# A change to a kernel

A Trainium2 kernel in raw Bass. Each change is traced through the code before it is run; then its result is given, and at the end why.

## The inputs

The reference program's inputs, by name, type and shape:

~~~text
L0_attn_x: float32 [1, 8192, 512]
L0_attn_W_in: float32 [512, 1536]
L0_attn_b_in: float32 [1536]
L0_attn_short_w: float32 [1536, 3]
L0_attn_short_b: float32 [1536]
L0_attn_W1: float32 [3, 64]
L0_attn_b1: float32 [64]
L0_attn_f1: float32 [64]
L0_attn_W2: float32 [64, 64]
L0_attn_b2: float32 [64]
L0_attn_f2: float32 [64]
L0_attn_W3: float32 [64, 512]
L0_attn_b3: float32 [512]
L0_attn_filter_bias: float32 [512]
L0_attn_W_out: float32 [512, 512]
L0_attn_b_out: float32 [512]
L0_ffn_controller: float32 [512, 32, 4]
L0_ffn_f1: float32 [512, 32, 4, 32]
L0_ffn_bias: float32 [32, 4, 32]
L0_ffn_f2: float32 [32, 4, 32, 512]
~~~

## The kernel

This version passes the check below. Parts that the changes do not touch are left out, as marked.

~~~python
from contextlib import ExitStack
import concourse.bass as bass
import numpy as np
from concourse import mybir
ALU = mybir.AluOpType
ACT = mybir.ActivationFunctionType
AX = mybir.AxisListType
F32 = mybir.dt.float32
F32R = mybir.dt.float32r
ds = bass.ds
P = 128
L = 8192
D = 512
DT = D // P
# ... lines 15 to 24 left out
ES = 128
EF = 32
GT = 32
G = L // GT
NT = L // P
Q = ES // 4
EPS = 1e-5
AHEAD = 3
ONE = 1
# ... lines 34 to 65 left out
def pipelined(eng, count, body):
    def step(j, off):
        def at(lag):
            s, use = (off + lag) % 2, j + (off + lag) // 2
            return (s, use) if not isinstance(j, int) or 0 <= 2 * use + s < count else None
        body(at)
    for n in range(-4, 2):
        step(n // 2, n % 2)
    with eng.Fori(1, count // 2 - 2) as j:
        step(j, 0)
        step(j, 1)
    for n in range(count - 4, count + 1):
        step(n // 2, n % 2)
def front_tables(ctx, nc):
    def sb(name, shape, dt=F32):
        return ctx.enter_context(nc.sbuf_tensor("f_" + name, shape, dt))
    return {"fwd": sb("fwd", [P, 2, P]), "fwd_h": sb("fwd_h", [P, 2, 2 * N2]),
            "fwd_x": sb("fwd_x", [P, 2, N2]), "inv": sb("inv", [P, 2, 2, P]),
            "w_a": sb("w_a", [P, D], F32R), "w_b": sb("w_b", [HID + 3, D], F32R),
            "ones": [sb(f"ones_{n}", [P, 3 * N2], F32R) for n in ("high", "low")]}
def output_tables(ctx, nc):
    def sb(name, shape, dt=F32):
        return ctx.enter_context(nc.sbuf_tensor("t_" + name, shape, dt))
    return {"wout": [sb(f"wout_{n}", [P, DT, D], F32R) for n in ("high", "low")], "ctrl": sb("ctrl", [P, DT, ES]),
            "ident": sb("ident", [P, P]), "grow": sb("grow", [P, DT, P]), "grow_c": sb("grow_c", [P, DT, N2]),
            "fbias": sb("fbias", [P, DT]), "bout": sb("bout", [P, D]), "eps": sb("eps", [P, 1]),
            "idft": [sb(f"idft{s}", [P, 2, P]) for s in range(AHEAD)],
            "x0": [sb(f"x0{s}", [P, DT, P]) for s in range(AHEAD)], "x": [sb(f"x{s}", [P, D]) for s in range(AHEAD)]}
def front_phase(nc, sem, A, S, K, F):
# ... lines 95 to 98 left out
    with ExitStack() as ctx:
        def sb(name, shape, dt=F32):
            return ctx.enter_context(nc.sbuf_tensor("p_" + name, shape, dt))
        def ps(name, shape):
            return ctx.enter_context(nc.psum_tensor("p_" + name, shape, F32))
        ident = sb("ident", [P, P])
        win_s = [sb(f"win_{n}", [P, DT, 3 * D], F32R) for n in ("high", "low")]
# ... lines 106 to 110 left out
        shared, top = K, W * HC + 2 * J * D
        keep = sb("keep", [P, W, 2, N1 + 1])
        halo = [sb("halo0", [P, W, 2, N1])[:], shared[:, 0:W * HC].rearrange("p (w a n) -> p w a n", w=W, a=2)]
        vt = [shared[:, W * HC + s * J * D:W * HC + (s + 1) * J * D].rearrange("p (j d) -> p j d", j=J) for s in range(2)]
# ... lines 115 to 119 left out
        sout = [K[:, top + s * D:top + (s + 1) * D] for s in range(2)] + [sb(f"sout{s}", [P, D])[:] for s in range(2, NS)]
# ... lines 121 to 128 left out
        pz = [ps(f"ps{s}", [P, D]) for s in range(2)]
# ... lines 130 to 138 left out
        u_ps, t_ok, halo_ok, chain = (sem(f"p_{n}") for n in ("u_ps", "t_ok", "halo_ok", "chain"))
        v_ok, v_turned, vt_ok, s_ps, sout_ok = (sem(f"p_{n}") for n in ("v_ok", "v_turned", "vt_ok", "s_ps", "sout_ok"))
        arg_ps, arg2_ps, red_ok, red2_ok, h1_ok, h2_ok, f_chain, f_turned, ht_ok, h_ps, hs_ok = (
            sem(f"p_{n}") for n in ("arg_ps", "arg2_ps", "red_ok", "red2_ok", "h1_ok", "h2_ok", "f_chain", "f_turned",
                                    "ht_ok", "h_ps", "hs_ok"))
# ... lines 144 to 148 left out
        NW, NK, NF = 1, 6, 12
# ... lines 150 to 155 left out
        def at(x):
# ... lines 157 to 159 left out
        def _(sp):
# ... lines 161 to 174 left out
            def load_dft(i):
                if i >= 2:
                    sp.wait_ge(h_ps, ONE + i - 1)
# ... lines 178 to 180 left out
            for x in range(W):
                sp.dma_start(win[x], wd[:, :, at(x)]).then_inc(w_in[x], 16)
# ... lines 183 to 188 left out
            sp.dma_start(ident[:], A["ident"]).then_inc(consts, 16)
# ... lines 190 to 204 left out
            def load_filter_out():
                sp.wait_ge(x_low, ONE + NCH - 1)
                w3 = A["W3"].rearrange("h (a c) -> h a c", a=2)
                b3 = A["b3"].rearrange("(o a c) -> o a c", o=1, a=2).to_broadcast([3, 2, HC])
# ... lines 209 to 256 left out
        def _(pool):
            for g in range(1, NCH + 1):
                c = wide(g)
                pool.wait_ge(x_high, ONE + g + 1)
                if g >= 2:
                    pool.wait_ge(u_ps, ONE + (g - 1) * W)
                split_low(pool, xT_s[g % 2][1][:, :, c], xT[:, :, c], xT_s[g % 2][0][:, :, c]).then_inc(x_low, 1)
        @block.tensor
        def _(pe):
            def unit(g, x):
# ... lines 267 to 286 left out
                o.then_inc(u_ps, 1)
            def turn_v(m):
                pe.wait_ge(v_ok, ONE + m + 1)
                pe.wait_ge(vt_ok, ONE + m)
                for j in range(J):
                    o = pe.transpose(pv[:, j, :], t[2][m % 2][:, j * P:(j + 1) * P], ident[:])
                o.then_inc(v_turned, 1)
            def stage(i, x):
# ... lines 295 to 306 left out
                if x == STAGES - 1:
                    o.then_inc(h_ps, 1)
# ... lines 309 to 316 left out
            def filter_turn(i):
                pe.wait_ge(h2_ok, ONE + i + 1)
                pe.wait_ge(ht_ok, ONE + i)
                for b in range(2):
                    o = pe.transpose(pf[:, 1, b * P:(b + 1) * P], h2[:, b * P:(b + 1) * P], ident[:])
# ... lines 322 to 325 left out
            pe.wait_ge(f_in, ONE + 16 * NF)
# ... lines 327 to 342 left out
        def _(act):
            def high(g):
                c = wide(g)
                act.wait_ge(x_in, ONE + (g + 1) * 16)
                if g >= 2:
                    act.wait_ge(u_ps, ONE + (g - 1) * W)
# ... lines 349 to 355 left out
            def tap(i, x):
# ... lines 357 to 359 left out
                act.wait_ge(u_ps, ONE + W + n + 1)
                if m >= 2:
                    if r == 0:
                        act.wait_ge(x0_st[m % 2], ONE + m // 2 * 16)
                    elif r == 1:
# ... lines 365 to 367 left out
                if i == NCH - 1:
                    nc.scalar.activation(t[r][m % 2][:, HC:CH].rearrange("p (a n) -> p a n", a=2), keep[:, w, :, 1:N1 + 1],
                                         ACT.Identity, bias=tbias[:, w:w + 1], scale=taps[:, w, 2:3])
                c = wide(i + 1)
                nc.scalar.activation(t[r][m % 2][:, c], pu[(W + n) % 3][:, c], ACT.Identity, bias=tbias[:, w:w + 1],
# ... lines 373 to 391 left out
            def high_w(x):
                act.wait_ge(w_in[x], ONE + 16)
                split_high(nc.scalar.copy, win_s[0][:, :, at(x)], win[x]).then_inc(w_high, 1)
# ... lines 395 to 397 left out
            for x in range(W):
# ... lines 399 to 402 left out
                act.wait_ge(u_ps, ONE + x + 1)
                keep_halo(0, x)
            act.wait_ge(ready, ONE + 2)
            for i in range(NCH + 1):
# ... lines 407 to 411 left out
                for x in range(W):
# ... lines 413 to 425 left out
                    elif i >= 2 and x == 0:
# ... lines 427 to 430 left out
        def _(dve):
# ... lines 432 to 435 left out
            for x in range(W):
                dve.wait_ge(w_high, ONE + x + 1)
                split_low(dve, win_s[1][:, :, at(x)], win[x], win_s[0][:, :, at(x)]).then_inc(w_low, 1)
            dve.wait_ge(consts, ONE + 16 * NK)
            step = Steps(dve, bias_step)
            step(dve.tensor_tensor(tsum[:], taps[:, :, 0], taps[:, :, 1], ALU.add))
            step(dve.tensor_tensor(tsum[:], tsum[:], taps[:, :, 2], ALU.add))
            step(dve.tensor_tensor(tbias[:], bin_[:], tsum[:], ALU.mult))
            dve.tensor_tensor(tbias[:], tbias[:], sbias[:], ALU.add).then_inc(ready, 1)
            step(dve.tensor_scalar(nbin[:], bin_[:], -1.0, None, ALU.mult))
            dve.wait_ge(bias_step, ONE + 4)
            dve.tensor_copy(keep[:, :, :, 0],
                            nbin[:].rearrange("p (w a) -> p w a", a=1).to_broadcast([P, W, 2])).then_inc(ready, 1)
            dve.wait_ge(ready, ONE + 2)
            dve.wait_ge(f_in, ONE + 16 * NF)
# ... lines 451 to 455 left out
            def angles(i, n):
# ... lines 457 to 460 left out
                elif i:
# ... lines 462 to 464 left out
                step = Steps(dve, f_chain, (2 * i + n) * 6)
                step(dve.tensor_scalar(arg[:], pf[:, 0, :], par[:, b:b + 1], par[:, f:f + 1], ALU.add, ALU.mult))
                step(dve.tensor_scalar(turns[:], arg[:], float(1 / (2 * np.pi)), magic, ALU.mult, ALU.add))
                step(dve.tensor_scalar(turns[:], turns[:], magic, None, ALU.subtract))
                for c in (c1, c2, c3):
                    step(dve.scalar_tensor_tensor(arg[:], turns[:], -c, arg[:], ALU.mult, ALU.add))
                dve.tensor_scalar(red[:], arg[:], pi, -pi, ALU.min, ALU.max).then_inc((red_ok, red2_ok)[n], 1)
            def taps_add(i, x):
# ... lines 473 to 475 left out
                T, U, B = t[r][m % 2], pu[(W + n) % 3], halo_of(i)
                base = m * PER + 4 * r
                def add(c, src, tap):
                    to = T[:, c].rearrange("p (a n) -> p a n", n=N1)
                    return dve.scalar_tensor_tensor(to, src.rearrange("p (a n) -> p a n", n=N1) if len(src.shape) == 2 else src,
                                                    taps[:, w, tap:tap + 1], to, ALU.mult, ALU.add)
                dve.wait_ge(t_ok, ONE + n + 1)
                known = 2 * N1 if i == NCH - 1 else 3 * N1
                if i == NCH - 1:
                    add(slice(3 * N1, CH), keep[:, w, 0:1, 1:N1 + 1], 1).then_inc(saved_ok, 1)
                add(slice(0, N1), B[:, w, 1:2, :], 1).then_inc(chain, 1)
                if i + 1 < NCH:
                    dve.wait_ge(halo_ok, ONE + W + n + 1)
                add(slice(N1, N1 + known), U[:, 0:known], 1).then_inc(chain, 1)
# ... lines 490 to 492 left out
                add(slice(HC, CH), U[:, 0:HC], 0).then_inc(chain, 1)
                add(slice(0, HC), B[:, w, :, :], 0).then_inc(chain, 1)
            def gate(m):
                i, k, q = m // DT, m % DT, m % 2
                dve.wait_ge(chain, ONE + m * PER + 12)
                dve.scalar_tensor_tensor(t[2][q][:], t[2][q][:], damp_c[:, k, i:i + 1], t[1][q][:], ALU.mult, ALU.mult
                                         ).then_inc(chain, 1)
                dve.wait_ge(chain, ONE + m * PER + 13)
                dve.tensor_tensor(t[2][q][:], t[2][q][:], damp[:, k, :], ALU.mult).then_inc(v_ok, 1)
            def keep_ht(i):
                dve.wait_ge(f_turned, ONE + i + 1)
                if i >= 2:
                    dve.wait_ge(h_ps, ONE + i - 1)
                dve.tensor_copy(ht[i % 2][:].rearrange("p b h j -> p (b h j)"), pf[:, 1, :]).then_inc(ht_ok, 1)
            def keep_hs(i):
                dve.wait_ge(h_ps, ONE + i + 1)
                if i >= 2:
                    dve.wait_ge(hs_st[i % 2], ONE + i // 2 * 32)
                dve.tensor_copy(hs[i % 2][:], p_h[:].rearrange("p (j a) h -> p j a h", a=1).to_broadcast(
# ... lines 512 to 535 left out
def frequency_phase(nc, sem, A, S, F, O):
    PAIRS = SLOTS // 2
    NA, NH, NV, NG, NY, NT2, NZ = 4, 3, 4, 3, 3, 2, 3
    B = N2
    LAG = 2
    with ExitStack() as ctx:
        def sb(name, shape, dt=F32):
            return ctx.enter_context(nc.sbuf_tensor("q_" + name, shape, dt))
# ... lines 544 to 546 left out
        wout = sb("wout", [P, DT, D])
        av = [sb(f"av{s}", [P, 2, D]) for s in range(NA)]
# ... lines 549 to 551 left out
        v = [sb(f"v{s}", [P, 2, D]) for s in range(NV)]
        y = [sb(f"y{s}", [P, 2, D]) for s in range(NY)]
        y2 = [sb(f"y2{s}", [P, 2, D]) for s in range(NT2)]
        z = [sb(f"z{s}", [P, 2, D]) for s in range(NZ)]
        pv = [ps(f"pv{s}", [P, D]) for s in range(2)]
        ph = ps("ph", [P, 3, 2, B])
        pg = [ps(f"pg{r}", [P, D]) for r in range(NG)]
        pz = [ps(f"pz{s}", [P, D]) for s in range(2)]
        carried, tiles_in, w_in, w_high, w_low = (sem(f"q_{n}") for n in ("carried", "tiles_in", "w_in", "w_high", "w_low"))
        v_ps, v_ok, h_ps, h_high, h_ok, g_ps, g_used, y_ok, z_ps, z_ok = (sem(f"q_{n}") for n in (
            "v_ps", "v_ok", "h_ps", "h_high", "h_ok", "g_ps", "g_used", "y_ok", "z_ps", "z_ok"))
# ... lines 563 to 580 left out
        def _(sp):
            def load(p):
                s = p % NA
                if p >= NA:
                    sp.wait_ge(v_ps, ONE + 2 * (p - NA) + 2)
                    sp.wait_ge(h_ps, ONE + p - NA + 1)
# ... lines 587 to 608 left out
            for p in range(-2, PAIRS + LAG):
# ... lines 610 to 622 left out
                if p == PAIRS // 4:
# ... lines 624 to 627 left out
                    sp.dma_start(O["bout"][:], A["b_out"].rearrange("(a d) -> a d", a=1).to_broadcast([P, D])
                                 ).then_inc(carried, 16)
                    sp.dma_start(O["ctrl"][:], A["ffn_controller"].rearrange("(k p) e -> p k e", p=P)).then_inc(carried, 16)
                    sp.dma_start(O["ident"][:], A["ident"]).then_inc(carried, 16)
# ... lines 632 to 636 left out
        def _(pe):
# ... lines 638 to 647 left out
            def spectra(p):
# ... lines 649 to 652 left out
                for a in range(2):
                    m = pe.matmul(ph[:, 0:2, a, :], ah[s][:, a, :], fwd_h[:, 1 if 2 * p + a else 0, :], start=True, stop=True)
                    if p == 0:
                        m = pe.matmul(ph[:, 2, a, :], ah[s][:, a, :], fwd_x[:, a, :], start=True, stop=True)
                m.then_inc(h_ps, 1)
# ... lines 658 to 689 left out
        def _(act):
# ... lines 691 to 695 left out
            def keep_h(p):
                act.wait_ge(h_ps, ONE + p + 1)
# ... lines 698 to 700 left out
                split_high(nc.scalar.copy, h_a[p % NH][:, 0:n, :], ph[:, 0:n].rearrange("p r a b -> p r (a b)")
# ... lines 702 to 721 left out
        def _(pool):
            nc.gpsimd.memset(O["eps"][:], EPS)
            for p in range(PAIRS):
# ... lines 725 to 728 left out
                for r in range(2):
                    pool.wait_ge(g_used, ONE + 4 * p + 3 + r)
                    pool.tensor_tensor(y[p % NY][:, r, :], y[p % NY][:, r, :], y2[p % NT2][:, r, :],
                                       (ALU.subtract, ALU.add)[r]).then_inc(y_ok, 1)
        @block.vector
        def _(dve):
            def low_h(p):
                s, n = p % NH, blocks(p)
                dve.wait_ge(h_high, ONE + p + 1)
                split_low(dve, h_b[s][0:HID, 0:n, :], ph[0:HID, 0:n].rearrange("p r a b -> p r (a b)"),
                          h_a[s][0:HID, 0:n, :]).then_inc(h_ok, 1)
            def multiply(p):
# ... lines 741 to 745 left out
                for r, half, dst, to in products(p):
                    k = tile(p, r)
                    dve.wait_ge(g_ps, ONE + k + 1)
                    into = (y[p % NY] if dst is y else y2[p % NT2])[:, to, :]
                    dve.tensor_tensor(into, pg[k % NG][:], v[p % NV][:, half, :], ALU.mult).then_inc(g_used, 1)
# ... lines 751 to 755 left out
def output_phase(nc, sem, A, S, K, O):
    TILES = N2
    HALF = TILES // 2
    UG = 16
    UNITS = N1 // UG
    NZ, NR = 3, 6
    with ExitStack() as ctx:
        def sb(name, shape):
            return ctx.enter_context(nc.sbuf_tensor("o_" + name, shape, F32))
        def ps(name, shape):
            return ctx.enter_context(nc.psum_tensor("o_" + name, shape, F32))
        ctrl, ident, grow, grow_c, fbias, bout, eps, wout_s = (O[n] for n in (
            "ctrl", "ident", "grow", "grow_c", "fbias", "bout", "eps", "wout"))
        zin = [sb(f"zin{s}", [P, 2, D]) for s in range(NZ)]
        idft, x0 = O["idft"], O["x0"]
        res = O["x"] + [sb(f"res{s}", [P, D]) for s in range(AHEAD, NR)]
# ... lines 772 to 783 left out
        po = [ps(f"po{s}", [P, D]) for s in range(2)]
# ... lines 785 to 787 left out
        x_in, x1_st = ([sem(f"o_{n}{s}") for s in range(NR)] for n in ("x_in", "x1_st"))
        (c_ps, c_used, gate_ok, offs_ok, y1_ok, y_ok, x_sum, o_ps, res_ok, stats_ok, var_ok, std_ok, inv_ok, norm_ok,
         out_ok, x_turned, xT_ok, l_ps, l_ok, top_ok) = (sem(f"o_{n}") for n in (
             "c_ps", "c_used", "gate_ok", "offs_ok", "y1_ok", "y_ok", "x_sum", "o_ps", "res_ok", "stats_ok", "var_ok",
# ... lines 792 to 803 left out
        def _(sp):
# ... lines 805 to 807 left out
            def load_z(n):
                s = n % NZ
                if n >= NZ:
                    sp.wait_ge(c_ps, ONE + n - NZ + 1)
# ... lines 812 to 821 left out
            def load_x(n):
                s = n % NR
                if n >= NR:
                    sp.wait_ge(x1_st[s], ONE + n // NR * 16)
                    sp.wait_ge(x_turned, ONE + n - NR + 1)
                sp.dma_start(res[s][:], xd[n]).then_inc(x_in[s], 16)
            def store_x1(n):
                sp.wait_ge(out_ok, ONE + n + 1)
                sp.dma_start(x1d[n], res[n % NR][:]).then_inc(x1_st[n % NR], 16)
# ... lines 831 to 840 left out
            for s in range(NR):
                sp.wait_ge(x1_st[s], ONE + 16 * len(range(s, TILES, NR)))
        @block.gpsimd
        def _(pool):
            for n in range(TILES):
# ... lines 846 to 849 left out
                pool.tensor_tensor(gate[n % 2][:], x0[n % NZ][:], grow_c[:, :, n:n + 1].to_broadcast([P, DT, P]),
                                   ALU.mult).then_inc(gate_ok, 1)
                if n >= AHEAD:
                    pool.wait_ge(x_in[n % NR], ONE + (n // NR + (n % NR >= AHEAD)) * 16)
                pool.tensor_tensor(res[n % NR][:], res[n % NR][:], bout[:], ALU.add).then_inc(x_sum, 1)
        @block.tensor
        def _(pe):
            def conv(n):
# ... lines 858 to 865 left out
                m.then_inc(c_ps, 1)
# ... lines 867 to 874 left out
            def turn(n):
                pe.wait_ge(out_ok, ONE + n + 1)
                pe.wait_ge(xT_ok, ONE + n)
                for k in range(DT):
                    m = pe.transpose(px[:, k, :], res[n % NR][:, k * P:(k + 1) * P], ident[:])
# ... lines 880 to 887 left out
            for n in STEPS:
# ... lines 889 to 894 left out
                if 0 <= n - 2 < TILES:
                    turn(n - 2)
        @block.scalar
        def _(act):
# ... lines 899 to 907 left out
            def root(n):
                act.wait_ge(var_ok, ONE + n + 1)
                nc.scalar.activation(std[n % 2][:], mv[n % 2][:, 1:2], ACT.Sqrt, bias=eps[:]).then_inc(std_ok, 1)
            def finish(n):
                act.wait_ge(norm_ok, ONE + n + 1)
                nc.scalar.activation(res[n % NR][:], res[n % NR][:], ACT.Identity, bias=mv[n % 2][:, 3:4],
# ... lines 914 to 938 left out
        def _(dve):
            def gated(n):
                s = n % 2
                dve.wait_ge(c_ps, ONE + n + 1)
# ... lines 943 to 945 left out
                dve.tensor_tensor(y[s][:], pc[s][:], grow[:], ALU.mult).then_inc(c_used, 1)
                dve.wait_ge(c_used, ONE + n + 1)
                dve.wait_ge(gate_ok, ONE + n + 1)
                dve.tensor_tensor(y[s][:], y[s][:], gate[s][:], ALU.mult).then_inc(y1_ok, 1)
                dve.wait_ge(y1_ok, ONE + n + 1)
                dve.wait_ge(offs_ok, ONE + n + 1)
                dve.tensor_tensor(y[s][:], y[s][:], offs[s][:], ALU.add).then_inc(y_ok, 1)
            def scale(n):
# ... lines 954 to 957 left out
                dve.tensor_scalar(x[:, 3:4], x[:, 0:1], x[:, 2:3], -1.0, ALU.mult, ALU.mult).then_inc(norm_ok, 1)
            def moments(n):
                r = res[n % NR]
                dve.wait_ge(o_ps, ONE + n + 1)
                dve.wait_ge(x_sum, ONE + n + 1)
                dve.tensor_tensor(r[:], po[n % 2][:], r[:], ALU.add).then_inc(res_ok, 1)
                dve.wait_ge(res_ok, ONE + n + 1)
                dve.bn_stats(stats[n % 2][:], r[:]).then_inc(stats_ok, 1)
                dve.wait_ge(stats_ok, ONE + n + 1)
                if n >= 2:
                    dve.wait_ge(out_ok, ONE + n - 1)
                dve.bn_aggr(mv[n % 2][:, 0:2], stats[n % 2][:]).then_inc(var_ok, 1)
            def low_y(n):
                dve.wait_ge(y_high, ONE + n + 1)
                if n >= 2:
                    dve.wait_ge(o_ps, ONE + n - 1)
                split_low(dve, y_s[n % 2][1][:], y[n % 2][:], y_s[n % 2][0][:]).then_inc(y_low, 1)
            def keep_logits(n):
                best, now = top[n // HALF], logit[:, :, n // HALF, n % HALF]
                dve.wait_ge(l_ps, ONE + n // 2 + 1)
                dve.tensor_scalar(now, pl[:, n % 2], float(tie[n % HALF]), None, ALU.add).then_inc(l_ok, 1)
                dve.wait_ge(l_ok, ONE + n + 1)
                if n % HALF:
                    dve.wait_ge(top_ok, ONE + n)
                    dve.tensor_tensor(best[:], best[:], now, ALU.max).then_inc(top_ok, 1)
                else:
                    dve.tensor_copy(best[:], now).then_inc(top_ok, 1)
            def choose(u):
                half, g = u // UNITS, u % UNITS * UG
                by_group = logit[:, g:g + UG, half, :]
                dve.wait_ge(top_ok, ONE + (half + 1) * HALF)
                dve.tensor_tensor(by_group, by_group,
                                  top[half][:, g:g + UG].rearrange("p (g a) -> p g a", a=1).to_broadcast([P, UG, GT]),
                                  ALU.is_equal)
            for n in STEPS:
                if 0 <= n + 1 < TILES:
                    gated(n + 1)
                if 0 <= n - 1 < TILES:
                    scale(n - 1)
                if 0 <= n + 1 < TILES:
                    low_y(n + 1)
                if 0 <= n < TILES:
                    moments(n)
                if 0 <= n - 3 < TILES and n % 2 == 0:
                    for a in range(2):
                        keep_logits(n - 4 + a)
                for u in chosen(n):
                    choose(u)
def experts_phase(nc, sem, A, S, K):
    GC = 64
    CHUNKS = G // GC
# ... lines 1009 to 1036 stand in the diff
        x_in = [sem(f"e_x_in{s}") for s in range(NX0)]
        ff_in = [sem(f"e_ff_in{s}") for s in range(NF)]
        u_ps, taken_ok = sem("e_u_ps"), [sem(f"e_taken_ok{s}") for s in range(2)]
        h_ps, hid_ok = sem("e_h_ps"), sem("e_hid_ok")
        res_in, res_st = ([sem(f"e_{n}{s}") for s in range(NR)] for n in ("res_in", "res_st"))
        late_in, late_st = ([sem(f"e_{n}{s}") for s in range(NL)] for n in ("late_in", "late_st"))
        c_ps, res_ok, stats_ok, var_ok, std_ok, inv_ok, norm_ok, out_ok = (sem(f"e_{n}") for n in (
            "c_ps", "res_ok", "stats_ok", "var_ok", "std_ok", "inv_ok", "norm_ok", "out_ok"))
        sem.start(nc)
        block = ctx.enter_context(nc.Block(no_gpsimd_drain=True))
# ... lines 1047 to 1063 stand in the diff
        number, taker, taken_by = {}, [], []
        for kind, c, i, on in numbered():
            number[kind, c, i] = len(taker)
            taken_by.append(1 + taker.count(on))
            taker.append(on)
        def x_slot(c, m):
            return m % (NX if c else NX0)
        def x_tile(c, m):
            return xt[m % NX][:] if c else first_xt[m % NX0]
        def x_uses(c, m):
            return (2 if c else 0) + (c - 1) * (TC // NX) * (c > 0) + m // (NX if c else NX0) + 1
        def res_of(m):
            return late[(m - LATE) % NL] if m >= LATE else res[m % NR][:]
        def stored_to(m):
            return late_st[(m - LATE) % NL] if m >= LATE else res_st[m % NR]
        @block.sync
        def _(sp):
            xr = S["X1"].rearrange("(n p) d -> n p d", p=P)
            def load_x(c, m):
                if c == 0 and m >= NX0:
                    sp.wait_ge(u_ps, ONE + number["send", 0, 2 * (m - NX0) + 1] + 1)
                elif c == 1 and m < NX:
                    sp.wait_ge(u_ps, ONE + number["send", 0, 2 * (m + NX0) + 1] + 1)
                elif c and m < NX:
                    sp.wait_ge(u_ps, ONE + number["send", c - 1, 2 * (m + TC - NX) + 1] + 1)
                elif c:
# ... lines 1090 to 1099 stand in the diff
                    if m >= LATE + NL:
                        sp.wait_ge(late_st[x], ONE + (m - LATE) // NL * 16)
                    elif x < NR:
                        for s in range(NR):
                            sp.wait_ge(res_st[s], ONE + 16 * len(range(s, LATE, NR)))
                    elif x < NR + NX:
                        sp.wait_ge(u_ps, ONE + number["send", CHUNKS - 1, 2 * TC - 1] + 1)
                    else:
                        sp.wait_ge(u_ps, ONE + number["quad", CHUNKS - 1, Q - 1] + 1)
                    sp.dma_start(res_of(m), xr[m]).then_inc(late_in[x], 16)
                else:
                    if m >= NR:
                        sp.wait_ge(res_st[m % NR], ONE + m // NR * 16)
                    sp.dma_start(res_of(m), xr[m]).then_inc(res_in[m % NR], 16)
            sp.dma_start(ident[:], A["ident"]).then_inc(consts, 16)
            sp.dma_start(side[:], A["side"]).then_inc(consts, 16)
            for m in range(2):
                load_x(0, m)
# ... lines 1118 to 1124 stand in the diff
                    if c == 0 and m + NX0 < TC:
                        load_x(0, m + NX0)
                    if c and m + NX < TC:
# ... lines 1128 to 1136 stand in the diff
                            for m in range(NX):
                                load_x(c + 1, m)
                            for m in range(NR):
                                load_res(c * TC + m)
                        else:
                            for m in range(NR + NX):
                                load_res(LATE + m)
            for m in range(NR + NX, TC):
                load_res(LATE + m)
            for s in range(NL):
                sp.wait_ge(late_st[s], ONE + 16 * TC // NL)
        @block.gpsimd
        def _(pool):
            nc.gpsimd.memset(eps[:], EPS).then_inc(eps_ok, 1)
        @block.tensor
        def _(pe):
            def bank_pair(u):
                if u >= NU:
                    pe.wait_ge(taken_ok[taker[u - NU]], ONE + taken_by[u - NU])
                return pun[u % NU]
            def all_taken(u):
                for on in (ON_ACT, ON_DVE):
                    pe.wait_ge(taken_ok[on], ONE + taker[:u + 1].count(on))
            def choices(c, b):
                to = bank_pair(number["pick", c, b])[:, 0]
                for m in range(PT):
                    t = (c * TC + b * PT + m) * P
                    x = pe.transpose(to[:, m * ES:(m + 1) * ES], K[:, t:t + P], ident[:])
                x.then_inc(u_ps, 1)
            def dispatch(c, m):
                b = m // PT
                u = number["pick", c, b]
                pe.wait_ge(x_in[x_slot(c, m)], ONE + x_uses(c, m) * 16)
                pe.wait_ge(taken_ok[taker[u]], ONE + taken_by[u])
                to = [bank_pair(number["send", c, 2 * m + h]) for h in range(2)]
                for k in range(DT):
# ... lines 1173 to 1197 stand in the diff
                    for h in range(2):
                        r = slice(h * 2 * EF, (h + 1) * 2 * EF)
                        x = pe.matmul(to[:, h, k * P:(k + 1) * P], ff[w][r, 1, k * P:(k + 1) * P], hid[s][r, :],
                                      start=True, stop=True)
                x.then_inc(u_ps, 1)
            def turn(c, n):
# ... lines 1204 to 1210 stand in the diff
                for b in range(2):
                    u = number["turn", c, 2 * m + b]
                    pe.wait_ge(taken_ok[taker[u]], ONE + taken_by[u])
                if j >= 2:
                    pe.wait_ge(res_ok, ONE + j - 1)
                for g in range(4):
                    r = slice(g * GT, (g + 1) * GT)
                    n = c * GP + 2 * m + g // 2
                    x = pe.matmul(pq[j % 2][r, :], K[:, j * P + g * GT:j * P + (g + 1) * GT], it[n % NI][:, g % 2, :],
                                  start=True, stop=True)
                x.then_inc(c_ps, 1)
            pe.wait_ge(consts, ONE + 48)
# ... lines 1223 to 1229 stand in the diff
                    if c and m < TC:
                        turn(c - 1, 2 * m)
# ... lines 1232 to 1238 stand in the diff
                    if c == CHUNKS and m:
                        combine(c - 1, m - 1)
# ... lines 1241 to 1251 stand in the diff
                return
# ... lines 1253 to 1266 stand in the diff
                    eng.wait_ge(c_ps, ONE + (j - NI) // 2 + 1)
                out, at = it[j % NI][:].rearrange("p g d -> p (g d)"), at.rearrange("p a x -> p (a x)")
            copy(out, at).then_inc(taken_ok[on], 1)
        @block.scalar
        def _(act):
            dst = S["out"].rearrange("a (n p) d -> (a n) p d", p=P)
            act.wait_ge(eps_ok, ONE + 1)
            def root(m):
                act.wait_ge(var_ok, ONE + m + 1)
                nc.scalar.activation(std[m % 2][:], mv[m % 2][:, 1:2], ACT.Sqrt, bias=eps[:]).then_inc(std_ok, 1)
            def finish(m):
                act.wait_ge(norm_ok, ONE + m + 1)
                nc.scalar.activation(res_of(m), res_of(m), ACT.Identity, bias=mv[m % 2][:, 3:4],
                                     scale=mv[m % 2][:, 2:3]).then_inc(out_ok, 1)
                act.wait_ge(out_ok, ONE + m + 1)
                act.dma_start(dst[m], res_of(m)).then_inc(stored_to(m), 16)
            def take(kind, c, n):
# ... lines 1284 to 1292 stand in the diff
                        take("turn", c - 1, 2 * m)
                    if c and m >= behind:
# ... lines 1295 to 1308 stand in the diff
        @block.vector
        def _(dve):
# ... lines 1311 to 1326 stand in the diff
                if m >= LATE:
                    dve.wait_ge(late_in[(m - LATE) % NL], ONE + ((m - LATE) // NL + 1) * 16)
                else:
                    dve.wait_ge(res_in[m % NR], ONE + (m // NR + 1) * 16)
                dve.tensor_tensor(res_of(m), pq[m % 2][:], res_of(m), ALU.add).then_inc(res_ok, 1)
            def moments(m):
                dve.wait_ge(res_ok, ONE + m + 1)
                dve.bn_stats(stats[m % 2][:], res_of(m)).then_inc(stats_ok, 1)
                dve.wait_ge(stats_ok, ONE + m + 1)
                if m >= 2:
                    dve.wait_ge(out_ok, ONE + m - 1)
                dve.bn_aggr(mv[m % 2][:, 0:2], stats[m % 2][:]).then_inc(var_ok, 1)
            def scale(m):
                x = mv[m % 2]
                dve.wait_ge(std_ok, ONE + m + 1)
                dve.reciprocal(x[:, 2:3], std[m % 2][:]).then_inc(inv_ok, 1)
                dve.wait_ge(inv_ok, ONE + m + 1)
                dve.tensor_scalar(x[:, 3:4], x[:, 0:1], x[:, 2:3], -1.0, ALU.mult, ALU.mult).then_inc(norm_ok, 1)
            def take(kind, c, n):
                keep(dve, dve.tensor_copy, ON_DVE, kind, c, n)
            clear(0)
            dve.wait_ge(consts, ONE + 48)
# ... lines 1349 to 1369 stand in the diff
                            clear(c)
# ... lines 1371 to 1381 stand in the diff
            phase(nc, Semaphores(ctx, nc), A, S, *tables)
    with nc.sbuf_tensor("k_shared", [P, L], F32) as K:
        with ExitStack() as made:
            F = front_tables(made, nc)
            run(front_phase, K, F)
            O = output_tables(made, nc)
            run(frequency_phase, F, O)
            run(output_phase, K, O)
        run(experts_phase, K)
def constants():
    f = np.float32
    c = {"ident": np.eye(P), "side": np.eye(2)[np.arange(P) // GT % 2]}
    t = (np.arange(L, dtype=f) / f(L - 1)).astype(f)
    ang = (f(2.0 * np.pi) * np.arange(L, dtype=f) / f(L)).astype(f)
    phase = (f(0.0001) * ang).astype(f)
    pos = np.stack([t, np.cos(phase), -np.sin(phase)])[:, ::-1].reshape(3, N1, N2).transpose(0, 2, 1)
    c["pos"] = pos.reshape(3, NCH, 2, CH // 2).transpose(2, 0, 1, 3).reshape(6, NCH, CH // 2)
    delta = np.abs(np.linspace(np.log(0.01) / 0.3, np.log(0.01) / 1.5, D)).astype(f).astype(np.float64)
    dk = delta.reshape(DT, P).T[:, :, None]
    J = CH // N1
    c["damp"] = np.exp(-dk * (np.arange(J)[:, None] + N2 * np.arange(N1)).reshape(-1) / (L - 1))
    c["damp_c"] = np.exp(-dk * np.arange(NCH) * J / (L - 1))
    c["grow"] = np.exp(-dk * (1 - N2 * np.arange(N1) / (L - 1)))
    c["grow_c"] = np.exp(dk * np.arange(N2) / (L - 1))
    n1, n2, k1 = np.arange(N1)[:, None, None], np.arange(N2)[None, :, None], np.arange(SLOTS)[None, None, :]
    th = 2 * np.pi * ((N2 * n1 + n2) * k1 % N) / N
    alt = np.where(np.arange(N1) % 2, -1.0, 1.0)
    re, im = np.cos(th), -np.sin(th)
    im[:, :, 0] = alt[:, None]
    c["dft1"] = np.stack([re, im], axis=2)
    back = np.stack([2 * np.cos(th), -2 * np.sin(th)], axis=0) / 256
    back[0, :, :, 0] = 1 / 256
    back[1, :, :, 0] = alt[:, None] / 256
    c["idft2"] = back.transpose(3, 2, 0, 1)
    a = np.arange(N2)
    w = 2 * np.pi * (np.outer(a, a) % N2) / N2
    C, Sn = np.cos(w), np.sin(w)
    fwd = np.block([[C, -Sn], [Sn, C]])
    inv = np.block([[C, Sn], [-Sn, C]]) / N2
    fwd0 = np.zeros((P, P))
    inv0 = np.zeros((P, P))
    fwd0[:N2, 0] = 1
    fwd0[:N2, N2] = np.where(a % 2, -1.0, 1.0)
    inv0[0, :N2] = 1
    inv0[N2, :N2] = np.where(a % 2, -1.0, 1.0)
    for p in range(1, 32):
        v = 2 * np.pi * a * p / N2
        fwd0[:N2, p], fwd0[:N2, N2 + p] = np.cos(v), -np.sin(v)
# ... lines 1430 to 1449 left out
SCRATCH = {"X0": (D, L),
           "SV": (SLOTS, SPITCH, D), "SH": (SLOTS, 2 * N2, 2 * HID), "ONES": (3, SLOTS // 2, 3, 2, N2), "Z": (N2, ZPITCH, D), "X1": (L, D)}
def laid_out(inputs):
# ... lines 1453 to 1457 left out
    x = a["L0_attn_x"][0].reshape(N1, N2, D)
    a["L0_attn_xT"] = np.concatenate([x[:, -2:], x[:, :-2]], axis=1).transpose(2, 1, 0).reshape(D, L)
    a["L0_ffn_controller"] = a["L0_ffn_controller"].reshape(D, 4, Q).transpose(0, 2, 1).reshape(D, ES)
    f1 = a.pop("L0_ffn_f1").reshape(DT, P, 4, Q, EF).transpose(1, 3, 0, 2, 4).reshape(P, Q, 1, D)
    a["L0_ffn_bias"] = a["L0_ffn_bias"].reshape(4, Q, EF).transpose(0, 2, 1).reshape(P, Q)
    f2 = a.pop("L0_ffn_f2").reshape(4, Q, EF, D).transpose(0, 2, 1, 3).reshape(P, Q, 1, D)
    a["L0_ffn_f"] = np.concatenate([f1, f2], axis=2)
    return {name: np.ascontiguousarray(v) for name, v in a.items()}
def build(nc, arrays, debug=()):
    A, S = {}, {}
# ... lines 1468 to 1472 left out
        S[name] = nc.dram_tensor("s_" + name, shape, F32, kind=kind).ap()
    S["out"] = nc.dram_tensor("out_0", (1, L, D), F32, kind="ExternalOutput").ap()
# ... lines 1475 to 1484 left out
~~~

## The check

Each version is built for the chip and then run in the instruction-level simulator with its race detector on. The run must end, and the outputs must be finite and agree with the reference within bounds. A version can fail by a data race, a semaphore race, a deadlock, NaN or inf, wrong values, a read of memory that it has not written, or a refusal by the build. The simulator fills memory that was never written with NaN and refuses most reads of bytes that still belong to an earlier tile.

## Change 1, to the kernel above

~~~diff
--- before.py
+++ after.py
@@ -1009,28 +1009,29 @@
     TC = GC * GT // P
     PT = TC // 4
     GP = GC // 2
-    NU, NF, NX, NI, NR, NL, NX0 = 3, 4, 2, 3, 3, 8, 8
+    NU, NO, NF, NX, NI, NR, NL, NX0 = 3, 4, 8, 2, 3, 3, 8, 8
     LATE = (CHUNKS - 1) * TC
     ON_ACT, ON_DVE = 0, 1
     with ExitStack() as ctx:
         def sb(name, shape, dt=F32):
             return ctx.enter_context(nc.sbuf_tensor("e_" + name, shape, dt))
         taken = sb("taken", [P, DT * GC * ES])
-        rows = taken[:].rearrange("p (k n e) -> p k n e", k=DT, e=ES)
+        rows = taken[:].rearrange("p (k b e g) -> p k b e g", k=DT, b=GP, e=ES)
         ident, side, eps = sb("ident", [P, P]), sb("side", [P, 2]), sb("eps", [P, 1])
-        bias, nbias, back = sb("bias", [P, Q]), sb("nbias", [P, Q]), sb("back", [P, Q, 2])
-        ff = [sb(f"ff{s}", [P, 2, D]) for s in range(NF)]
+        bias, nbias, back = sb("bias", [P, Q]), sb("nbias", [P, Q]), sb("back", [P, Q, 4])
+        own = [sb(f"ff{s}", [P, 2, D]) for s in range(NO)]
         xt = [sb(f"xt{s}", [P, D]) for s in range(NX)]
         it = [sb(f"it{s}", [P, 2, D]) for s in range(NI)]
-        picked = [sb(f"picked{b}", [P, PT, ES]) for b in range(3)]
-        hid = [sb(f"hid{s}", [P, GC * 2]) for s in range(2)]
+        picked = sb("picked", [P, 2, PT * ES])
+        ff = own + [picked] + it
+        hid = [sb(f"hid{s}", [P, GP * 4]) for s in range(4)]
         res = [sb(f"res{s}", [P, D]) for s in range(NR)]
         stats = [sb(f"stats{s}", [P, 6]) for s in range(2)]
         mv = [sb(f"mv{s}", [P, 4]) for s in range(2)]
         std = [sb(f"std{s}", [P, 1]) for s in range(2)]
         pun = [ctx.enter_context(nc.psum_tensor(f"e_pun{s}", [P, 2, D], F32)) for s in range(NU)]
         pq = [ctx.enter_context(nc.psum_tensor(f"e_pq{s}", [P, D], F32)) for s in range(2)]
-        ph = [p[:, 0:GC * 2] for p in pq]
+        ph = [pq[s // 2][:, s % 2 * GP * 4:(s % 2 + 1) * GP * 4] for s in range(4)]
         first_xt = [x[:] for x in xt] + [i[:, h, :] for i in it for h in range(2)]
         late = [r[:] for r in res] + [x[:] for x in xt] + [ff[0][:, 0, :], ff[0][:, 1, :], ff[1][:, 0, :]]
         consts, eps_ok, zero_ok, prep, back_ok = (sem(f"e_{n}") for n in ("consts", "eps_ok", "zero_ok", "prep", "back_ok"))
@@ -1047,17 +1048,16 @@
         def numbered():
             for c in range(CHUNKS + 1):
                 if c < CHUNKS:
-                    yield "pick", c, 0, ON_ACT
-                    yield "pick", c, 1, ON_ACT
+                    yield "pick", c, 0, ON_DVE
                 for m in range(TC + 1):
                     if c and m < TC:
                         yield "turn", c - 1, 2 * m, ON_ACT
-                        yield "turn", c - 1, 2 * m + 1, ON_DVE if c < CHUNKS or m % 2 else ON_ACT
+                        yield "turn", c - 1, 2 * m + 1, ON_ACT
                     if c < CHUNKS and m:
-                        yield "send", c, 2 * m - 2, ON_ACT
-                        yield "send", c, 2 * m - 1, ON_ACT if c and m % 2 else ON_DVE
-                        if m in (PT, 2 * PT):
-                            yield "pick", c, m // PT + 1, ON_ACT
+                        yield "send", c, 2 * m - 2, ON_DVE
+                        yield "send", c, 2 * m - 1, ON_ACT
+                        if m % PT == 1 and m < 3 * PT:
+                            yield "pick", c, m // PT + 1, ON_DVE
                 if c < CHUNKS:
                     for i in range(Q):
                         yield "quad", c, i, (ON_ACT, ON_DVE)[i % 2]
@@ -1090,10 +1090,17 @@
                     sp.wait_ge(u_ps, ONE + number["send", c, 2 * (m - NX) + 1] + 1)
                 sp.dma_start(x_tile(c, m), xr[c * TC + m]).then_inc(x_in[x_slot(c, m)], 16)
             def load_weights(n):
-                if n >= NF:
+                c, x = n // Q, n % NF
+                if n % Q < NF and x == NO:
+                    sp.wait_ge(u_ps, ONE + number["send", c, 2 * TC - 1] + 1)
+                elif n % Q < NF and x > NO and c == 0:
+                    sp.wait_ge(u_ps, ONE + number["send", 0, 2 * TC - 1] + 1)
+                elif n % Q < NF and x > NO:
+                    sp.wait_ge(c_ps, ONE + c * TC)
+                elif n >= NF:
                     b = n - NF
                     sp.wait_ge(u_ps, ONE + number["quad", b // Q, b % Q] + 1)
-                sp.dma_start(ff[n % NF][:], A["ffn_f"][:, n % Q]).then_inc(ff_in[n % NF], 16)
+                sp.dma_start(ff[x][:], A["ffn_f"][:, n % Q]).then_inc(ff_in[x], 16)
             def load_res(m):
                 if m >= LATE:
                     x = (m - LATE) % NL
@@ -1118,7 +1125,7 @@
             sp.dma_start(bias[:], A["ffn_bias"]).then_inc(consts, 16)
             for m in range(2, NX0):
                 load_x(0, m)
-            for n in range(NF):
+            for n in range(NO):
                 load_weights(n)
             for c in range(CHUNKS):
                 for m in range(TC):
@@ -1128,9 +1135,11 @@
                         load_x(c, m + NX)
                     if c and NX - 1 <= m < TC - NR + NX - 1:
                         load_res((c - 1) * TC + m + NR - NX + 1)
+                for i in range(NO, NF):
+                    load_weights(c * Q + i)
                 for i in range(Q):
                     n = c * Q + i
-                    if n + NF < CHUNKS * Q:
+                    if i + NF < Q or i + NF < Q + NO and c + 1 < CHUNKS:
                         load_weights(n + NF)
                     if i == Q // 2:
                         if c + 1 < CHUNKS:
@@ -1173,25 +1182,25 @@
                     for g in range(4):
                         r = slice(g * GT, (g + 1) * GT)
                         w = pe.matmul(to[g // 2][:, g % 2, k * P:(k + 1) * P], x_tile(c, m)[r, k * P:(k + 1) * P],
-                                      picked[(4 * c + b) % 3][r, m % PT, :], start=True, stop=True)
+                                      picked[r, b % 2, m % PT * ES:(m % PT + 1) * ES], start=True, stop=True)
                         if k == DT - 1 and g % 2:
                             w.then_inc(u_ps, 1)
             def layer1(c, i):
                 n = c * Q + i
-                s, w = n % 2, n % NF
+                s, w = n % 4, n % NF
                 pe.wait_ge(ff_in[w], ONE + (n // NF + 1) * 16)
-                if i >= 2:
-                    pe.wait_ge(hid_ok, ONE + n - 1)
-                to = ph[s].rearrange("p (n a) -> p n a", a=2)
+                if i >= 4:
+                    pe.wait_ge(hid_ok, ONE + n // 2 * 2 - 2)
+                to = ph[s].rearrange("p (b a g) -> p b a g", a=2, g=2)
                 for k in range(DT):
                     for e in range(4):
                         r = slice(e * EF, (e + 1) * EF)
-                        x = pe.matmul(to[r, :, e % 2], ff[w][:, 0, k * P + e * EF:k * P + (e + 1) * EF],
-                                      rows[:, k, :, 4 * i + e], start=(k == 0), stop=(k == DT - 1))
+                        x = pe.matmul(to[r, :, e % 2, :], ff[w][:, 0, k * P + e * EF:k * P + (e + 1) * EF],
+                                      rows[:, k, :, 4 * i + e, :], start=(k == 0), stop=(k == DT - 1))
                 x.then_inc(h_ps, 1)
             def layer2(c, i):
                 n = c * Q + i
-                s, w = n % 2, n % NF
+                s, w = n % 4, n % NF
                 to = bank_pair(number["quad", c, i])
                 pe.wait_ge(hid_ok, ONE + n + 1)
                 for k in range(DT):
@@ -1204,7 +1213,7 @@
                 to = bank_pair(number["turn", c, n])
                 for g in range(2):
                     for k in range(DT):
-                        x = pe.transpose(to[:, g, k * P:(k + 1) * P], rows[:, k, 2 * n + g, :], ident[:])
+                        x = pe.transpose(to[:, g, k * P:(k + 1) * P], rows[:, k, n, :, g], ident[:])
                 x.then_inc(u_ps, 1)
             def combine(c, m):
                 j = c * TC + m
@@ -1223,7 +1232,6 @@
             for c in range(CHUNKS + 1):
                 if c < CHUNKS:
                     choices(c, 0)
-                    choices(c, 1)
                 if c:
                     all_taken(number["quad", c - 1, Q - 1])
                 for m in range(TC + 1):
@@ -1232,7 +1240,7 @@
                         turn(c - 1, 2 * m + 1)
                     if c < CHUNKS and m:
                         dispatch(c, m - 1)
-                        if m in (PT, 2 * PT):
+                        if m % PT == 1 and m < 3 * PT:
                             choices(c, m // PT + 1)
                     if c and c < CHUNKS and m < TC:
                         combine(c - 1, m)
@@ -1241,11 +1249,13 @@
                 if c < CHUNKS:
                     all_taken(number["send", c, 2 * TC - 1])
                     pe.wait_ge(zero_ok, ONE + c + 1)
-                    layer1(c, 0)
-                    for i in range(Q):
-                        if i + 1 < Q:
-                            layer1(c, i + 1)
-                        layer2(c, i)
+                    for i in range(-2, Q, 2):
+                        for a in range(2):
+                            if i + 2 < Q:
+                                layer1(c, i + 2 + a)
+                        for a in range(2):
+                            if i >= 0:
+                                layer2(c, i + a)
         def keep(eng, copy, on, kind, c, n):
             u = number[kind, c, n]
             if taker[u] != on:
@@ -1253,14 +1263,13 @@
             eng.wait_ge(u_ps, ONE + u + 1)
             at = pun[u % NU][:]
             if kind == "pick":
-                out, at = picked[(4 * c + n) % 3][:].rearrange("p m e -> p (m e)"), at[:, 0]
+                out, at = picked[:, n % 2], at[:, 0]
             elif kind == "send":
                 m, half = n // 2, n % 2
-                out = rows[:, :, 4 * m + 2 * half:4 * m + 2 * half + 2].rearrange("p k g e -> p g k e")
-                at = at.rearrange("p g (k e) -> p g k e", k=DT)
+                out, at = rows[:, :, 2 * m + half], at.rearrange("p g (k e) -> p k e g", k=DT)
             elif kind == "quad":
-                out = rows[:, :, :, 4 * n:4 * n + 4].rearrange("p k n (h a) -> p (k n) h a", h=2)
-                at = at.rearrange("p h (n a) -> p n h a", a=2)
+                out = rows[:, :, :, 4 * n:4 * n + 4, :].rearrange("p k b (h a) g -> p (k b) h (a g)", h=2)
+                at = at.rearrange("p h (b x) -> p b h x", x=4)
             else:
                 j = c * GP + n
                 if j >= NI:
@@ -1284,9 +1293,6 @@
                 keep(act, nc.scalar.copy, ON_ACT, kind, c, n)
             for c in range(CHUNKS + 1):
                 behind = 1 if c < CHUNKS else 2
-                if c < CHUNKS:
-                    take("pick", c, 0)
-                    take("pick", c, 1)
                 for m in range(TC + behind):
                     j = (c - 1) * TC + m - behind
                     if c and m < TC:
@@ -1295,14 +1301,10 @@
                         root(j)
                     if c and m < TC:
                         take("turn", c - 1, 2 * m + 1)
-                    if c < CHUNKS and m:
-                        take("send", c, 2 * m - 2)
                     if c and m >= behind:
                         finish(j)
                     if c < CHUNKS and m:
                         take("send", c, 2 * m - 1)
-                        if m in (PT, 2 * PT):
-                            take("pick", c, m // PT + 1)
                 if c < CHUNKS:
                     for i in range(Q):
                         take("quad", c, i)
@@ -1311,16 +1313,16 @@
             def clear(c):
                 if c:
                     dve.wait_ge(res_ok, ONE + c * TC)
-                for p in ph:
-                    x = dve.memset(p, 0.0)
+                for p in pq:
+                    x = dve.memset(p[:, 0:2 * GP * 4], 0.0)
                 x.then_inc(zero_ok, 1)
             def hidden(c, i):
                 n = c * Q + i
-                dve.wait_ge(h_ps, ONE + n + 1)
-                if i >= 2:
-                    dve.wait_ge(u_ps, ONE + number["quad", c, i - 2] + 1)
-                dve.scalar_tensor_tensor(hid[n % 2][:].rearrange("p (n a) -> p n a", a=2), ph[n % 2].rearrange("p (n a) -> p n a", a=2),
-                                         nbias[:, i:i + 1], back[:, i:i + 1, :].to_broadcast([P, GC, 2]), ALU.max, ALU.add
+                dve.wait_ge(h_ps, ONE + n // 2 * 2 + 2)
+                if i >= 4:
+                    dve.wait_ge(u_ps, ONE + number["quad", c, i - 4] + 1)
+                dve.scalar_tensor_tensor(hid[n % 4][:].rearrange("p (b x) -> p b x", x=4), ph[n % 4].rearrange("p (b x) -> p b x", x=4),
+                                         nbias[:, i:i + 1], back[:, i:i + 1, :].to_broadcast([P, GP, 4]), ALU.max, ALU.add
                                          ).then_inc(hid_ok, 1)
             def add(m):
                 dve.wait_ge(c_ps, ONE + m + 1)
@@ -1349,21 +1351,23 @@
             step = Steps(dve, prep)
             step(dve.tensor_scalar(nbias[:], bias[:], 0.0, None, ALU.min))
             step(dve.tensor_scalar(bias[:], bias[:], 0.0, None, ALU.max))
-            for x in range(2):
-                step(dve.scalar_tensor_tensor(back[:, :, x], bias[:], side[:, x:x + 1], nbias[:], ALU.mult, ALU.add))
+            for x in range(4):
+                step(dve.scalar_tensor_tensor(back[:, :, x], bias[:], side[:, x // 2:x // 2 + 1], nbias[:], ALU.mult, ALU.add))
             step(dve.tensor_tensor(bias[:], bias[:], nbias[:], ALU.add))
             dve.tensor_scalar(nbias[:], bias[:], -1.0, None, ALU.mult).then_inc(back_ok, 1)
             dve.wait_ge(back_ok, ONE + 1)
             for c in range(CHUNKS + 1):
                 behind = 1 if c < CHUNKS else 2
+                if c < CHUNKS:
+                    take("pick", c, 0)
                 for m in range(TC + behind):
                     j = (c - 1) * TC + m - behind
-                    if c and m < TC:
-                        take("turn", c - 1, 2 * m + 1)
                     if c and m >= behind:
                         scale(j)
                     if c < CHUNKS and m:
-                        take("send", c, 2 * m - 1)
+                        take("send", c, 2 * m - 2)
+                        if m % PT == 1 and m < 3 * PT:
+                            take("pick", c, m // PT + 1)
                     if c and behind - 1 <= m < TC + behind - 1:
                         add(j + 1)
                         if c < CHUNKS and m == TC - 1:
@@ -1371,11 +1375,13 @@
                         moments(j + 1)
                 if c == CHUNKS:
                     break
-                hidden(c, 0)
-                for i in range(Q):
-                    if i + 1 < Q:
-                        hidden(c, i + 1)
-                    take("quad", c, i)
+                for i in range(-2, Q, 2):
+                    for a in range(2):
+                        if i + 2 < Q:
+                            hidden(c, i + 2 + a)
+                    for a in range(2):
+                        if i >= 0:
+                            take("quad", c, i + a)
 def program(nc, A, S):
     def run(phase, *tables):
         with ExitStack() as ctx:
~~~

### Trace

1. The hunks in order.
 - Constants and buffers: NF 4→8 with NO=4; `ff = own + [picked] + it`. `rows` becomes (k b e g). `hid` has 4 slots. `ph` is four 128-column slices, two per `pq` bank. `back` is 4 wide.
 - `numbered`: picks and even sends go to DVE; turns and odd sends go to ACT; picks 1–3 move to m = 1, 5, 9.
 - `load_weights`: new waits for the slots that share bytes.
 - SP loops: NO slots at first, slots 4–7 once per chunk, prefetch trimmed.
 - `dispatch`, `layer1`, `layer2`, `turn`: new indices and a pairwise `hid_ok` wait.
 - PE loop: one early `choices`, layers in pairs.
 - `keep`: new patterns.
 - ACT and DVE loops: takes moved. `clear`, `hidden` and `back` resized.

2. Sizes. CHUNKS=4, TC=16, PT=4, GP=32, Q=32. `picked` is [128,2,512], the shape of `ff` and `it`, so `ff` has 4+1+3=8 entries, equal to NF. `rows` is 4·32·128·2 = 32768, equal to DT·GC·ES. SBUF: `picked` falls 6→4 KiB, `hid` gains 1 KiB, `back` 256 B, so the total shrinks. PSUM stays at 3·2+2 = 8 banks. `ff_in` gains four semaphores; the printed experts list is about 56.

3. Index agreement. Send writes `rows[:, :, 2 * m + half]` from `p g (k e) -> p k e g`. Dispatch puts group g of tile m in `to[g // 2][:, g % 2]`, so b = 2m+g//2 and the last index is g%2. Turn reads `rows[:, k, n, :, g]`, group 2n+g: the same map. Layer 1 reads [128,32,2] at expert 4i+e and writes `to[r, :, e % 2, :]`, column 4b+2a+g. `back[:, :, x]` uses `side` column x//2 = a, which matches. Layer 2 keeps 128 columns per k. The quad copy reads (b x), x=4, with 128 outer steps covering (k b), and writes `(a g)`. Strides merge: k 8192 = 32·256, a 2 = 2·1. All shapes are [128,128,2,4] on both sides, with fp32 in PSUM.

4. Two `ph` slices in one bank: does the second group's `start=(k == 0)` harm the first? The Trainium skill's PSUM page says `first_mm` clears bits, not data, over bank × written quadrants. Layer1(0) issues all 16 matmuls before layer1(1) starts, and each e owns its quadrant, so group 0's sums are complete when its bits go. The unwritten a-halves hold zeros from `clear`, which now covers columns 0:256 of both banks.

5. Bank conflicts on `pq`. Can DVE read slice 0 while PE writes slice 1? `hidden` waits `h_ps` ≥ ONE+n//2·2+2: n=0 waits for 2, n=31 for 32. In return layer1(4) and layer1(5) wait `hid_ok` ≥ ONE+2, so both reads of bank 0 are complete; layer1(30) waits for 28, covering hidden 26 and 27. In chunk c, i<4 has no `hid_ok` wait, but `zero_ok` ≥ ONE+c+1 follows `clear(c)`, which waits `res_ok` ≥ c·16. The next chunk's combine follows layer2(31), which waited for every `hid_ok`. Closed.

6. `hid` reuse: slot n%4 was read by layer2(n−4), and `hidden` waits `u_ps` of quad i−4. At i<4 in a later chunk, DVE has already taken quad 31, whose `u_ps` wait covers all earlier quads. Closed.

7. `picked` as ff[4]. Pick b writes half b%2. Pick 2 is issued at m=5 after dispatch(4), so its `u_ps` value follows dispatches 0–3, the last readers of half 0; pick 3 at m=9 follows dispatch(8), past tiles 4–7. Weight loads into ff[4] first come at i=4 and wait `send, c, 31`; PE by then has waited on pick 3's `taken_ok`. The last load is n=c·32+28, from i=20; i=28 gives 36, which fails `i + NF < Q + NO`. Does pick (c+1,0) overwrite weights of quad 28? Its wait on `u_ps` follows quad 31 in PE order, and the skill's TensorE page states that matmuls complete in program order.

8. `it` as ff[5..7]. In chunk 0 the halves are x tiles 2–7 of `first_xt`; loads wait for the last send. In chunk c they wait `c_ps` ≥ ONE+16c; combines before that point number exactly 16c, and they read every turn. The next turn's ACT write waits its own `u_ps`, after quads 29–31. Prefetch across the chunk boundary covers i=24..27 only, slots 0–3, which are `own`. Late results use ff[0] and ff[1], also `own`, after the last quad.

9. `ff_in` counts: each slot loads four times per chunk, and layer1 waits (n//8+1)·16: n=4 first 16, n=36 fifth 80. Chunk 0 puts four loads on slot 4 (n=4,12,20,28), so n=36 is the fifth. A previous load was consumed before the next is issued, either by the quad wait or by send/c_ps after it. No shared in-flight increments.

10. Numbering against execution. PE in a middle chunk: pick0, then per m T0 T1 S0 S1 and maybe P. DVE takes pick0, S0, P in that order; ACT takes T0, T1, S1. Quads alternate ACT and DVE. Each engine's order equals its `taken_by` count, and each `taken_ok` has one incrementing engine.

11. Deadlock through NU=3, middle chunk. T0(0) needs quad 30 taken, T1(0) quad 31. T0(1) needs pick0; S0(1) needs T1(0); S1(1) needs T0(1); P at m=1 needs T1(1). ACT takes T1(1) after root(0), which needs moments(0), which needs combine(0), already issued at m=0. S0(2) needs P, taken by DVE at m=1. At m=3, T1 needs S0(2), S0 needs S1(2), S1 needs T0(3). DVE's scale(m−1) needs root(m−1), after ACT's T0(m), whose bank depends on earlier takes only. At m=16 only S0 and S1 remain, with takes from m=15 and 16 itself. Chunk 4 has ACT turns only; turn 2m+1 waits combine m−1, which PE issues after that turn was produced and which needs only turns of m−1. No cycle.

12. Pair loop. PE: layer1 0,1,2,3, layer2 0,1, layer1 4,5, layer2 2,3. DVE: hidden 0–3, take 1, hidden 4,5, take 3, hidden 6,7. Quad 4 needs quad 1 taken, done before hidden(4). Hidden(6) needs quad 2, whose bank dates from the last sends; hidden(7) needs quad 3, which needs ACT's quad 0. The last trip, i=30, has only layer2(30), (31) against already issued hidden 30, 31. SP: layers 0–3 of each chunk use slots loaded earlier, so SP waiting for sends blocks nothing PE needs first.

13. In-place hazard on `rows`: a send at step m overwrites b=2m−2 and 2m−1, last read by turns of step m−1, and its `u_ps` wait follows them. A quad writes experts 4n..4n+3 after layer2(n), itself after `hid_ok` and `h_ps` of layer1(n).

14. Prep: `back` now takes four steps. `Steps` is in left-out lines; the calls keep the earlier form, and nothing printed contradicts them. `side[:, x // 2:x // 2 + 1]` stays inside two columns.

15. Weighing: no step leaves a failure. The riskiest new access is the weight DMA into `it` and `picked`; `sp.wait_ge(c_ps, ONE + c * TC)` and the wait on `send, c, 2 * TC - 1` order it. The two slices in one bank are closed by `h_ps, ONE + n // 2 * 2 + 2`. The forecast is a pass, with the remaining doubt in helper lines left out.

Verdict before the run: it passes the check (chance of passing: 88 in 100).

### Result

The version passed the check. It also gave the right result on a Trainium2 chip.

## Why change 1 passed

A near version failed with a data race:

~~~text
PsumBankConflict: PSUM bank conflict (core 0): DVE READ(e_pq0) and the earlier PE WRITE(e_pq0) both use PSUM bank 6, partitions 0-31, and nothing orders them: the earlier instruction is PE instruction #5889 and engine DVE is only synchronized with PE instructions through #5876.
Prior Instruction I-20319 :  PE Matmult out=[dt.float32@e_pq0_set+128:[[512, 32], [4, 32], [1, 2]]] in=[dt.float32@e_taken_set+24584:[[32768, 128], [256, 32], [1, 2]], dt.float32@e_ff1_set+384:[[1024, 128], [1, 32]]] start_tensor_calc=False stop_tensor_calc=True tile_size=(128, 32) tile_position=(0, 0) 
[cut]
~~~

From that version to this one:

~~~diff
--- before.py
+++ after.py
@@ -1319,5 +1319,5 @@
             def hidden(c, i):
                 n = c * Q + i
-                dve.wait_ge(h_ps, ONE + n + 1)
+                dve.wait_ge(h_ps, ONE + n // 2 * 2 + 2)
                 if i >= 4:
                     dve.wait_ge(u_ps, ONE + number["quad", c, i - 4] + 1)
~~~

The change puts two `ph` slices in one `pq` bank: `ph = [pq[s // 2][:, s % 2 * GP * 4:(s % 2 + 1) * GP * 4] for s in range(4)]`. DVE's read of slice 0 could therefore meet PE's write of slice 1. The deciding rule is in the Trainium skill's PSUM page: two engines on one bank and 32-partition quadrant collide even at disjoint columns. The message's bank and partitions agree with it.

The line that protects the read is `dve.wait_ge(h_ps, ONE + n // 2 * 2 + 2)`: hidden 0 and 1 both wait until the second layer of the pair is complete. In return, `pe.wait_ge(hid_ok, ONE + n // 2 * 2 - 2)` holds the next pair on that bank until both reads are complete.

The near version waited `ONE + n + 1`. Its message names the write at `e_pq0_set+128` from `e_taken_set+24584`, which is k=3 (24576) plus expert 4: `layer1` with i=1, e=0. That is the 13th of its 16 matmuls, and 5889 − 5876 = 13, so DVE was synchronized only through the end of `layer1` i=0. The message does not print the DVE instruction; it is likely `hidden` i=0. In the kernel before the change each `ph` had its own bank (`p[:, 0:GC * 2] for p in pq`), so `ONE + n + 1` was enough.

The trace in hindsight. The forecast was right. Step 5 decided it: it asked about slice 0 read while slice 1 is written, and closed it with the paired `h_ps` and `hid_ok` waits.

One step is false in a detail. Step 11 says combine m−1 "needs only turns of m−1"; `combine` also has `if j >= 2: pe.wait_ge(res_ok, ONE + j - 1)`, so it needs the add of tile m−3. That add comes earlier on DVE and does not need turn 2m+1, so no cycle follows. Step 11's remark on m=16 is loose too: with `NU` at 3 the banks of those two sends wait for T1(15) and S0(15), both taken at m=15, and for no take of m=16.

Step 14 rested on the left-out `Steps`, and step 15 left doubt on helper lines; the pass settles both for this check. Step 15 ranked the weight DMA as riskiest, while the near run broke at the shared bank.

To carry over. When a change packs two matmul outputs into one PSUM bank, check that a reader of either output waits for every matmul into that bank and quadrant that does not itself wait for that reader, and that the next writer waits for every reader. Disjoint columns do not separate them.
